# A change to a kernel

A Trainium2 kernel in raw Bass. Each change is traced through the code before it is run; then its result is given, and at the end why.

## The inputs

The reference program's inputs, by name, type and shape:

~~~text
L0_attn_hidden_states: float32 [8, 256, 256]
L0_attn_Wi: float32 [256, 256]
L0_attn_Wf: float32 [256, 256]
L0_attn_Wg: float32 [256, 256]
L0_attn_g_norm_weight: float32 [256]
L0_attn_Wo: float32 [256, 256]
L0_ffn_gate_w: float32 [8, 256]
L0_ffn_router_bias: float32 [8]
L0_ffn_W1: float32 [8, 256, 176]
L0_ffn_W3: float32 [8, 256, 176]
L0_ffn_W2: float32 [8, 176, 256]
L0_ffn_sw1: float32 [352, 256]
L0_ffn_sw3: float32 [352, 256]
L0_ffn_sw2: float32 [256, 352]
L1_attn_Wq: float32 [256, 256]
L1_attn_bq: float32 [256]
L1_attn_Wk: float32 [256, 256]
L1_attn_bk: float32 [256]
L1_attn_Wv: float32 [256, 256]
L1_attn_bv: float32 [256]
L1_attn_Wo: float32 [256, 256]
L1_attn_bo: float32 [256]
L1_ffn_gate_w: float32 [256, 16]
L1_ffn_expert_bias: float32 [16]
L1_ffn_shared_gate_w: float32 [256, 128]
L1_ffn_shared_up_w: float32 [256, 128]
L1_ffn_shared_down_w: float32 [128, 256]
L1_ffn_experts_gate_up: float32 [16, 256, 256]
L1_ffn_experts_down: float32 [16, 128, 256]
~~~

## The kernel

This version passes the check below. Parts that the changes do not touch are left out, as marked.

~~~python
import numpy as np
import concourse.bass as bass
from concourse import mybir
from contextlib import ExitStack
F32 = mybir.dt.float32
F16 = mybir.dt.float16
I32 = mybir.dt.int32
ALU = mybir.AluOpType
ACT = mybir.ActivationFunctionType
AX = mybir.AxisListType
P = 128
D = 256
KD = D // P
R = 8
B, S = 8, 256
BT = S // P
T = B * S
NTT = T // P
GT = 4
NG = NTT // GT
GW = GT * P
EPS = 1e-5
HEADS = 4
HD = D // HEADS
SCORE_SCALE = 0.5
# ... lines 26 to 35 left out
def macaron_kernel(nc, a, out):
    ctx = ExitStack()
    with ctx:
        def sb(name, shape, dt=F32):
            return ctx.enter_context(nc.sbuf_tensor(name, shape, dt))
        def sem(name):
            return ctx.enter_context(nc.semaphore(name))
        X = sb("X", [P, NTT, D])
        XT = sb("XT", [P, KD, T])
        XN = sb("XN", [P, NTT, D])
        ident = sb("ident", [P, P])
# ... lines 47 to 55 left out
        LAYERS = {}
        for n, m in (("f0", MOE0), ("f1", MOE1)):
            w2 = w2_at[:, :].rearrange("p (k e d) -> p k e d", k=len(m.KH), e=m.E)
            LAYERS[n] = dict(
                m=m,
                router=sb(n + "_router", [P, KD, m.E]),
                bias=sb(n + "_bias", [P, m.E]),
# ... lines 63 to 66 left out
                s2=sb(n + "_s2", [P, len(m.KS), D]),
            )
        hw = {n: sb("h_" + n, [P, KD, D]) for n in ("wf", "wi", "wg", "wo")}
        hnorm = sb("h_norm", [P, KD])
        aw = {n: sb("a_" + n, [P, KD, D]) for n in ("wq", "wk", "wv", "wo")}
        abq = sb("a_bq", [P, KD])
        abk = sb("a_bk", [P, KD])
        abv = sb("a_bv", [P, D])
        abo = sb("a_bo", [P, D])
# ... lines 76 to 79 left out
        zeros = sb("zeros", [P, D])
# ... lines 81 to 84 left out
        class Carve:
            def __init__(self):
                self.at = 0
            def __call__(self, *shape, dt=F32, parts=P):
# ... lines 89 to 92 left out
                ap = arena[0:parts, self.at:self.at + cols]
                self.at += cols
                assert self.at <= ARENA, self.at
# ... lines 96 to 122 left out
        shared_at = c.at
# ... lines 124 to 127 left out
        marks_end, c.at = c.at, shared_at
        xs = [c(D) for _ in range(R)]
# ... lines 130 to 133 left out
        ys = [c(D) for _ in range(R)]
        c.at = max(c.at, marks_end)
# ... lines 136 to 147 left out
        g_si = [c(GW) for _ in range(KD)]
        g_t1 = [c(GW) for _ in range(KD)]
        g_o = [c(GW) for _ in range(KD)]
        g_so = [c(GW) for _ in range(KD)]
        g_sq = c(2, KD, GW)
        g_gw = [c(GW) for _ in range(KD)]
        g_ms = c(NTT)
# ... lines 155 to 163 stand in the diff
        xTb = c(2, KD, S)
        mx = [c(2) for _ in range(2)]
        nm = [c(2) for _ in range(2)]
        sm = [c(2) for _ in range(2)]
        ri = [c(2) for _ in range(2)]
        bank = [ctx.enter_context(nc.psum_tensor(f"bank{i}", [P, 512], F32)) for i in range(8)]
        x_rows = nc.dram_tensor("slot_rows", (MOE1.TILES * P, D), F32, kind="Internal").ap()
        y_rows = {n: nc.dram_tensor(n + "_result_rows", (2 * T + L["m"].TILES * P, D), F32, kind="Internal").ap()
# ... lines 172 to 174 left out
        order = [("const", [(ident, a["ident"]), (ones, a["ones"]), (ones16, a["ones16"]),
                            (before16, a["before16"]), (iota, a["iota"]),
                            (tokens16, a["tokens16"]), (spare, a["spare"])])]
        for n in ("f0", "h", "f1", "a"):
            if n in LAYERS:
                L = LAYERS[n]
                order.append((n + "_router", [(L["router"], a[n + "_router"]), (L["bias"], a[n + "_bias"])]))
# ... lines 182 to 190 left out
            else:
                order.append(("a", [(aw[k], a["a_" + k]) for k in aw]
                              + [(abq, a["a_bq"]), (abk, a["a_bk"]), (abv, a["a_bv"]), (abo, a["a_bo"])]))
        for name, parts in order:
            loads[name] = (sem("in_" + name), 16 * len(parts))
        def load_now(eng, name):
            for dst, src in dict(order)[name]:
                full = dst[tuple(slice(None) for _ in dst.shape)]
# ... lines 199 to 205 stand in the diff
        class Count:
            def __init__(self, of, start):
                self.sem, self.start = of, start
            def __call__(self, n):
                return self.sem, self.start + n
        made, left_at = {}, {}
        def count(name, total):
# ... lines 213 to 218 left out
        def stage(number, kind, prev):
            totals = dict(stats=NTT, aggr=NG, stdev=NG, rstd=NG, xn=NTT, xT_psum=NTT, xT=NTT)
            mixes = kind in LAYERS
            lists = {}
            if mixes:
                m = LAYERS[kind]["m"]
                nk, tiles = len(m.KS), m.TILES
                totals |= dict(weighted1=NTT, combined1=NTT, slotted=1, rows_out=16 * 2 * NTT, rl_psum=NG, rl_copied=NG, lg_psum=NG, scored=1,
                               route=ROUTE_STEPS, both=1, pos_psum=1, marks=2, map_psum=1, rows=1, experts=1,
                               up=NG * nk, silu=NG * nk, hid=NG * nk, down=NTT, shared_added=NTT)
                totals |= {k: tiles for k in ("r_xT_psum", "r_xT", "r_up", "r_silu", "r_hid", "r_hT_psum",
                                              "r_hT", "r_down", "r_y")}
                lists = dict(row_in=(R, 16 * tiles // R), y_out=(R, 16 * tiles // R), y_in=(NG, 16 * (1 + KD)))
            elif kind == "h":
                totals |= {k: KD * NG for k in ("f_psum", "i_psum", "g_psum", "keep", "in_", "si", "sq", "t1",
# ... lines 234 to 242 stand in the diff
            return got
        stages, prev = [], None
        for number, kind in enumerate(["f0", "h", "f0", "f1", "a", "f1"]):
            if prev is not None:
                prev["before_attention"] = kind == "a"
            prev = stage(number, kind, prev)
            stages.append(prev)
        out_stored = sem("out_stored")
        def known(j):
            return isinstance(j, int)
        def after(j, n):
            return not known(j) or j >= n
        def rounds(eng, tiles, body, more=0, ahead=None):
            ahead = ahead or (lambda j, n: None)
            ahead(0, 2 * R - 2)
            for j in range(2 * R - 2):
                body(j, j % R, j // R)
            with eng.Fori(1, tiles // R - 1) as i:
                ahead(R * i + R - 2, R)
                for u in range(R - 2, 2 * R - 2):
                    body(R * i + u, u % R, i + u // R)
            ahead(tiles - 2, 2)
            for j in range(tiles - 2, tiles + more):
                body(j, j % R, j // R)
        def sequences(eng, body):
            body(0, 0)
            body(1, 1)
            with eng.Fori(1, B // 2 - 1) as i:
                body(2 * i, 0)
# ... lines 272 to 279 stand in the diff
            x_dram = a["x"].rearrange("(g t p) d -> g p t d", g=NG, p=P)
            def load_x(g):
                sp.dma_start(X[:, g * GT:(g + 1) * GT, :], x_dram[g]).then_inc(x_in[g], 16)
            load_x(0)
            load_now(sp, "const")
            load_x(1)
# ... lines 286 to 292 left out
            sp.dma_start(x_rows.rearrange("(n p) d -> p n d", p=P),
                         zeros[:, :].unsqueeze(1).broadcast_to((P, MOE1.TILES, D))).then_inc(rows_set, 16)
# ... lines 295 to 298 left out
            for n, s in enumerate(stages):
                if not s["mixes"]:
                    continue
                tiles = LAYERS[s["kind"]]["m"].TILES
                sp.wait_ge(*s["rows_out"](16 * 2 * NTT))
                sp.wait_ge(*s["map_psum"](1))
                def load_rows(j, q, r):
                    if after(j, R):
                        sp.wait_ge(*s["r_xT_psum"](j - R + 1))
                    sp.dma_start(xs[q], x_rows[bass.ds(j * P, P), :]).then_inc(s["row_in"][q].sem, 16)
                rounds(sp, tiles, load_rows)
                for q in range(R):
                    sp.wait_ge(*s["y_out"][q](16 * tiles // R))
# ... lines 312 to 323 left out
            for g in range(NG):
                sp.wait_ge(*last["x_new"](GT * (g + 1)))
                sp.dma_start(out_t[g], X[:, g * GT:(g + 1) * GT, :]).then_inc(out_stored, 16)
            sp.wait_ge(out_stored, 16 * NG)
        @block.gpsimd
        def _(pool):
# ... lines 330 to 335 left out
            def copy_sequence(s, b):
                pool.wait_ge(*s["xT"](BT * (b + 1)))
                if b >= 2:
                    pool.wait_ge(*s["v_psum"](b - 1))
                pool.tensor_copy(xTb[:, b % 2], XT[:, :, b * S:(b + 1) * S]).then_inc(s["xTb"].sem, 1)
            for n, s in enumerate(stages):
                if s["kind"] == "a":
                    for b in range(2, B):
# ... lines 344 to 346 left out
                tiles = LAYERS[s["kind"]]["m"].TILES
                pool.wait_ge(*s["slotted"](1))
                for i in range(NTT):
                    for k in range(2):
                        scatter(x_rows, slots[:, k, i:i + 1], XN[:, i, :], s["rows_out"])
                pool.wait_ge(*s["rows"](1))
                for j in range(tiles):
                    pool.wait_ge(*s["r_y"](j + 1))
# ... lines 355 to 365 stand in the diff
                    pool.wait_ge(*s["weighted1"](i + 1))
                    pool.tensor_tensor(X[:, i, :], XN[:, i, :], X[:, i, :], ALU.add).then_inc(s["combined1"].sem, 1)
        @block.scalar
        def _(act):
            act.wait_ge(eps_set, 1)
            def weight(s, g):
# ... lines 372 to 374 left out
                for i in range(GT * g, GT * (g + 1)):
                    act.activation(XN[:, i, :], XN[:, i, :], ACT.Copy,
                                   scale=wts[:, 0, i:i + 1]).then_inc(s["weighted1"].sem, 1)
            def stdev(s, g):
                act.wait_ge(*s["aggr"](g + 1))
                act.activation(sd[:, bass.ds(g * GT, GT)], mv[:, bass.ds(g * GT, GT), 1], ACT.Sqrt,
                               bias=epsc[:, :]).then_inc(s["stdev"].sem, 1)
            def copy_xT(s, g, t, banks=2):
                act.wait_ge(*s["xT_psum"](GT * g + t + 1))
                act.activation(XT[:, :, bass.ds((GT * g + t) * P, P)],
                               bank[t % banks][:, 0:D].rearrange("p (k n) -> p k n", k=KD),
                               ACT.Copy).then_inc(s["xT"].sem, 1)
            def mixture(s):
# ... lines 388 to 390 left out
                def logits(g):
                    act.wait_ge(*s["rl_psum"](g + 1))
                    act.activation(lgT[0:m.E, :], bank[6][0:m.E, :], ACT.Copy).then_inc(s["rl_copied"].sem, 1)
# ... lines 394 to 404 left out
                for g in range(NG):
                    for t in range(GT):
                        copy_xT(s, g, t)
# ... lines 408 to 413 left out
                def xT(j, q, r):
                    act.wait_ge(*s["r_xT_psum"](j + 1))
                    if after(j, 2):
                        act.wait_ge(*s["r_up"](j - 1))
                    act.activation(xsT[q % 2], bank[q % 2][:, 0:D].rearrange("p (k n) -> p k n", k=KD),
                                   ACT.Copy).then_inc(s["r_xT"].sem, 1)
                def silu(j, q, r):
                    act.wait_ge(*s["r_up"](j + 1))
                    if after(j, 2):
                        act.wait_ge(*s["r_hid"](j - 1))
                    act.activation(sg[q % 2][:, 0:m.H], bank[2 + q % 2][:, 0:m.H], ACT.Silu).then_inc(s["r_silu"].sem, 1)
                def y(j, q, r):
                    act.wait_ge(*s["r_down"](j + 1))
                    if after(j, R):
                        act.wait_ge(*s["y_out"][q](16 * r))
                    act.activation(ys[q], bank[6 + q % 2][:, 0:D], ACT.Copy).then_inc(s["r_y"].sem, 1)
                def step(j, q, r):
                    if not known(j) or j < m.TILES:
                        silu(j, q, r)
                    if not known(j) or j + 2 < m.TILES:
                        xT(j + 2, (q + 2) % R, None)
                    if after(j, 2):
                        y(j - 2, (q - 2) % R, r if q >= 2 else r - 1)
# ... lines 437 to 439 left out
            def recurrence(s):
                def first(g):
                    for c in range(KD):
                        n = KD * g + c
                        f, i, gate = (bank[2 + (3 * n + k) % 4][:, :] for k in range(3))
                        act.wait_ge(*s["f_psum"](n + 1))
# ... lines 446 to 448 left out
                        act.activation(g_in[c], f, ACT.Sigmoid, scale=-1.0).then_inc(s["in_"].sem, 1)
                        if g < 2:
                            copy_xT(s, g + 2, 2 * c, banks=1)
                        act.wait_ge(*s["i_psum"](n + 1))
                        act.activation(g_si[c], i, ACT.Sigmoid).then_inc(s["si"].sem, 1)
                        if g < 2:
                            copy_xT(s, g + 2, 2 * c + 1, banks=1)
# ... lines 456 to 461 left out
                        act.activation(g_gw[c], gate, ACT.Copy, scale=hnorm[:, c:c + 1]).then_inc(s["gw"].sem, 1)
                def mean_squares(half):
                    act.wait_ge(*s["ms_psum"](2 * half + 2))
                    act.activation(g_ms[:, 2 * GT * half:2 * GT * (half + 1)], bank[1][:, 2 * GT * half:2 * GT * (half + 1)],
                                   ACT.Sqrt, scale=1.0 / D, bias=epsc[:, :]).then_inc(s["ms"].sem, 1)
# ... lines 467 to 476 left out
                for g in range(NG):
                    stdev(s, g)
                    if g < 2:
                        for t in range(GT):
                            copy_xT(s, g, t, banks=1)
# ... lines 482 to 484 left out
                        mean_squares(0)
                    second(g)
                mean_squares(1)
            def attention(s):
                def copy_group(g):
                    for t in range(GT):
# ... lines 491 to 551 stand in the diff
                copy_group(1)
                sequences(act, step)
                step(B, 0)
            for s in stages:
                if s["mixes"]:
                    mixture(s)
                elif s["kind"] == "h":
# ... lines 559 to 564 left out
        def _(pe):
            loaded(pe, "const")
            def transpose_x(s, g, t, banks=2):
                i = GT * g + t
                pe.wait_ge(*s["xn"](i + 1))
                if i >= banks:
                    pe.wait_ge(*s["xT"](i - banks + 1))
                for k in range(KD):
                    last = pe.transpose(bank[t % banks][:, k * P:(k + 1) * P], XN[:, i, k * P:(k + 1) * P], ident[:, :])
                last.then_inc(s["xT_psum"].sem, 1)
            def mixture(s):
# ... lines 576 to 578 left out
                def logits_back(g):
                    pe.wait_ge(*s["rl_copied"](g + 1))
                    for t in range(GT):
                        i = GT * g + t
                        last = pe.transpose(bank[7][:, i * E:(i + 1) * E], lgT[0:E, t * P:(t + 1) * P], ident[0:E, 0:E])
# ... lines 584 to 601 left out
                def shared_down(g):
                    pe.wait_ge(*s["hid"](nk * (g + 1)))
                    for t in range(GT):
# ... lines 605 to 607 left out
                        for c, kp in enumerate(m.KS):
                            last = pe.matmul(bank[6 + i % 2][:, 0:D], f_HT[g % 3][0:kp, c, t * P:(t + 1) * P],
                                             L["s2"][0:kp, c, :], start=(c == 0), stop=(c == nk - 1))
                        last.then_inc(s["down"].sem, 1)
                def positions():
# ... lines 613 to 616 left out
                    for i in range(NTT):
                        n = NTT - i
                        last = pe.matmul(pos[:, (i + 1) * E:].rearrange("p (t e) -> p t e", e=E), ones16[:, :],
                                         marks[:, i * E:(i + 1) * E].unsqueeze(1).broadcast_to((P, n, E)),
# ... lines 621 to 655 left out
                def experts(j, n):
                    back = 2 if after(j, 2) else 0
# ... lines 658 to 662 left out
                def expert(j, q, ago):
                    at = j - held["first"] if known(j) else (q + ago - held["first"]) % R - ago
# ... lines 665 to 674 left out
                def hid(j, q, r):
# ... lines 676 to 678 left out
                    for k, kp in enumerate(m.KH):
                        last = pe.transpose(bank[4 + q % 2][0:kp, k * P:(k + 1) * P],
                                            hh[q % 2][:, k * P:k * P + kp], ident[:, :])
                    last.then_inc(s["r_hT_psum"].sem, 1)
                def down(j, q, r):
                    e = expert(j, q, 2)
                    pe.wait_ge(*s["r_hT"](j + 1))
                    if after(j, 2):
                        pe.wait_ge(*s["r_y"](j - 1))
                    for k, kp in enumerate(m.KH):
                        last = pe.matmul(bank[6 + q % 2][:, 0:D], hT[q % 2][0:kp, k, :],
                                         L["w2"][k][:, bass.ds(e, 1), :], start=(k == 0), stop=(k == len(m.KH) - 1))
                    last.then_inc(s["r_down"].sem, 1)
                def step(j, q, r):
                    if not known(j) or j < m.TILES:
                        up(j, q, r)
                    if not known(j) or j + 2 < m.TILES:
                        xT(j + 2, (q + 2) % R, r if q < R - 2 else r + 1)
                    if after(j, 1) and (not known(j) or j - 1 < m.TILES):
                        hid(j - 1, (q - 1) % R, None)
                    if after(j, 2):
                        down(j - 2, (q - 2) % R, None)
# ... lines 701 to 704 left out
                rounds(pe, m.TILES, step, more=2, ahead=experts)
            def recurrence(s):
                loaded(pe, "h")
                def transpose_group(g):
                    for t in range(GT):
                        transpose_x(s, g, t, banks=1)
                def project(g):
                    pe.wait_ge(*s["xT"](GT * (g + 1)))
                    for c in range(KD):
                        n = KD * g + c
                        for k, (w, psum) in enumerate((("wf", s["f_psum"]), ("wi", s["i_psum"]), ("wg", s["g_psum"]))):
# ... lines 716 to 722 left out
                            if g < 2 and k < 2:
                                transpose_x(s, g + 2, 2 * c + k, banks=1)
# ... lines 725 to 735 left out
                def project_out(g):
                    pe.wait_ge(*s["t"](KD * (g + 1)))
                    for t in range(GT):
                        i = GT * g + t
                        if i >= 2:
                            pe.wait_ge(*s["x_new"](i - 1))
                        for c in range(KD):
                            last = pe.matmul(bank[6 + t % 2][:, 0:D], g_t[:, g % 2, c, t * P:(t + 1) * P], hw["wo"][:, c, :],
                                             start=(c == 0), stop=(c == KD - 1))
                        last.then_inc(s["o_psum"].sem, 1)
# ... lines 746 to 754 left out
            def attention(s):
                loaded(pe, "a")
                def transpose_group(g):
                    for t in range(GT):
                        transpose_x(s, g, t, banks=1)
                def project(b, w, psum):
                    for c in range(KD):
                        for k in range(KD):
                            last = pe.matmul(bank[1][:, c * S:(c + 1) * S], aw[w][:, k, c * P:(c + 1) * P],
                                             XT[:, k, bass.ds(b * S, S)], start=(k == 0), stop=(k == KD - 1))
                    last.then_inc(psum.sem, 1)
                def queries(b):
                    pe.wait_ge(*s["xT"](BT * (b + 1)))
                    if after(b, 1):
# ... lines 769 to 775 stand in the diff
                    if after(b, 3):
                        pe.wait_ge(*s["x_new"](BT * (b - 2)))
                    for t in range(BT):
                        for k in range(KD):
# ... lines 780 to 848 stand in the diff
                transpose_group(1)
                values(0, 0)
                sequences(pe, step)
                step(B, 0)
            for s in stages:
                if s["mixes"]:
# ... lines 855 to 860 left out
        def _(dve):
            def x_tile(g, t):
                return X[:, bass.ds(GT * g + t, 1), :].rearrange("p a d -> p (a d)")
            def combine(s, g):
                dve.wait_ge(*s["y_in"][g](16 * (1 + KD)))
                for i in range(GT * g, GT * (g + 1)):
                    dve.wait_ge(*s["combined1"](i + 1))
                    x = X[:, i, :].rearrange("p (k d) -> p k d", k=KD)
                    dve.scalar_tensor_tensor(x, XT[:, :, i * P:(i + 1) * P], wts[:, 1, i:i + 1], x,
                                             ALU.mult, ALU.add).then_inc(s["x_new"].sem, 1)
            def moments(s, g):
                if s["prev"] is None:
                    dve.wait_ge(x_in[g], 16)
                else:
                    if s["prev"]["mixes"]:
                        combine(s["prev"], g)
                    dve.wait_ge(*s["prev"]["x_new"](GT * (g + 1)))
                for i in range(GT * g, GT * (g + 1)):
                    dve.bn_stats(st[:, i, :], X[:, i, :]).then_inc(s["stats"].sem, 1)
# ... lines 880 to 883 left out
            def normalise(s, g):
                span = slice(GT * g, GT * (g + 1))
                dve.wait_ge(*s["stdev"](g + 1))
                dve.reciprocal(rs[:, span], sd[:, span]).then_inc(s["rstd"].sem, 1)
                dve.wait_ge(*s["rstd"](g + 1))
                for i in range(GT * g, GT * (g + 1)):
                    dve.tensor_scalar(XN[:, i, :], X[:, i, :], mv[:, i, 0:1], rs[:, i:i + 1],
                                      ALU.subtract, ALU.mult).then_inc(s["xn"].sem, 1)
# ... lines 892 to 894 left out
            def mixture(s):
# ... lines 896 to 908 left out
                def over_experts(ap):
                    return ap.unsqueeze(2).broadcast_to((P, NTT, E))
                def choices():
                    dve.wait_ge(*s["scored"](1))
                    loaded(dve, s["kind"] + "_router")
                    chain(dve.tensor_tensor(sel, score, L["bias"][:, :].unsqueeze(1).broadcast_to((P, NTT, E)), ALU.add))
                    number = numbers.unsqueeze(1).broadcast_to((P, NTT, E))
                    for k in range(2):
                        top = f_top[:, k, :]
                        chain(dve.tensor_reduce(top, sel, AX.X, ALU.max))
                        chain(dve.tensor_tensor(tmp, sel, over_experts(top), ALU.is_equal))
                        chain(dve.scalar_tensor_tensor(tmp, number, float(E), tmp, ALU.subtract, ALU.mult))
                        chain(dve.tensor_reduce(f_sum, tmp, AX.X, ALU.min))
                        chain(dve.tensor_scalar(f_sum, f_sum, float(E), None, ALU.add))
                        chain(dve.tensor_tensor(oh[k], number, over_experts(f_sum), ALU.is_equal))
                        if k == 0:
                            chain(dve.scalar_tensor_tensor(sel, oh[0], -BIG, sel, ALU.mult, ALU.add))
                    chain(dve.memset(f_m16[:, NTT * E:(NTT + 1) * E], 0.0))
                    dve.tensor_tensor(f_m16[:, 0:NTT * E].rearrange("p (t e) -> p t e", e=E), oh[0], oh[1],
                                      ALU.add).then_inc(s["both"].sem, 1)
                def weights():
                    for k in range(2):
                        chain(dve.tensor_tensor(tmp, oh[k], score, ALU.mult))
                        chain(dve.tensor_reduce(f_top[:, k, :], tmp, AX.X, ALU.add))
                    chain(dve.tensor_tensor(f_sum, f_top[:, 0, :], f_top[:, 1, :], ALU.add))
                    if s["kind"] == "f0":
                        chain(dve.tensor_scalar(f_sum, f_sum, 1e-12, None, ALU.max))
                    else:
                        chain(dve.tensor_scalar(f_sum, f_sum, 1e-20, None, ALU.add))
                    chain(dve.reciprocal(f_sum, f_sum))
                    for k in range(2):
                        chain(dve.scalar_tensor_tensor(wts[:, k, :], f_top[:, k, :], 0.5, f_sum, ALU.mult, ALU.mult))
# ... lines 941 to 980 left out
                def rows():
# ... lines 982 to 989 left out
                    dve.tensor_tensor(f_rows[:, 0:NT], full, empty, ALU.add).then_inc(s["rows"].sem, 1)
                def shared_hidden(first, end):
                    for n in range(first, end):
# ... lines 993 to 997 left out
                        dve.tensor_tensor(f_HT[g % 3][0:kp, c, :], f_sg[n % 2][0:kp, :], bank[4 + n % 2][0:kp, :],
                                          ALU.mult).then_inc(s["hid"].sem, 1)
                def shared_add(g):
                    for t in range(GT):
                        i = GT * g + t
                        dve.wait_ge(*s["down"](i + 1))
                        dve.scalar_tensor_tensor(X[:, i, :], bank[6 + i % 2][:, 0:D], 0.5, X[:, i, :],
                                                 ALU.mult, ALU.add).then_inc(s["shared_added"].sem, 1)
# ... lines 1006 to 1026 left out
                weights()
# ... lines 1028 to 1031 left out
                def hid(j, q, r):
                    dve.wait_ge(*s["r_silu"](j + 1))
                    if after(j, 2):
                        dve.wait_ge(*s["r_hT_psum"](j - 1))
                    dve.tensor_tensor(hh[q % 2][:, 0:m.H], sg[q % 2][:, 0:m.H], bank[2 + q % 2][:, m.H:2 * m.H],
                                      ALU.mult).then_inc(s["r_hid"].sem, 1)
                def hidT(j, q, r):
                    dve.wait_ge(*s["r_hT_psum"](j + 1))
                    if after(j, 2):
# ... lines 1041 to 1044 left out
                def step(j, q, r):
                    if after(j, 1):
                        hidT(j - 1, (q - 1) % R, None)
                    if not known(j) or j < NT:
                        hid(j, q, r)
                rounds(dve, NT, step, more=1)
            def recurrence(s):
                def front(g):
                    for c in range(KD):
                        n = KD * g + c
                        dve.wait_ge(*s["si"](n + 1))
                        dve.tensor_tensor(g_t1[c], g_si[c], bank[2 + (3 * n + 1) % 4][:, :], ALU.mult).then_inc(s["t1"].sem, 1)
                        dve.wait_ge(*s["t1"](n + 1))
                        dve.tensor_tensor(g_t1[c], g_t1[c], g_in[c], ALU.mult).then_inc(s["t2"].sem, 1)
                        dve.wait_ge(*s["t2"](n + 1))
                        for b in range(GW // S):
                            seq = slice(b * S, (b + 1) * S)
                            last = dve.tensor_tensor_scan(g_o[c][:, seq], g_keep[c][:, seq], g_t1[c][:, seq], 0.0,
                                                          ALU.mult, ALU.add)
                        last.then_inc(s["scan"].sem, 1)
                def back(g):
                    for c in range(KD):
                        n = KD * g + c
                        dve.wait_ge(*s["so"](n + 1))
                        dve.tensor_tensor(g_so[c], g_o[c], g_so[c], ALU.mult).then_inc(s["t3"].sem, 1)
                        dve.wait_ge(*s["t3"](n + 1))
                        dve.wait_ge(*s["gw"](n + 1))
                        if g >= 2:
                            dve.wait_ge(*s["o_psum"](GT * (g - 1)))
                        dve.tensor_tensor(g_t[:, g % 2, c, :], g_so[c], g_gw[c], ALU.mult).then_inc(s["t"].sem, 1)
                def scales(half):
                    span = slice(2 * GT * half, 2 * GT * (half + 1))
                    dve.wait_ge(*s["ms"](half + 1))
                    dve.reciprocal(g_rms[:, span], g_ms[:, span]).then_inc(s["rms"].sem, 1)
                    dve.wait_ge(*s["rms"](half + 1))
                def add_out(s, g):
                    for i in range(GT * g, GT * (g + 1)):
                        dve.wait_ge(*s["o_psum"](i + 1))
                        dve.scalar_tensor_tensor(X[:, i, :], bank[6 + i % 2][:, 0:D], g_rms[:, i:i + 1], X[:, i, :],
                                                 ALU.mult, ALU.add).then_inc(s["x_new"].sem, 1)
# ... lines 1085 to 1089 left out
                for g in range(NG):
# ... lines 1091 to 1095 left out
                    back(g)
# ... lines 1097 to 1099 left out
            def attention(s):
                loaded(dve, "a")
                def rest(s, g):
                    normalise(s, g)
                    span = slice(GT * g, GT * (g + 1))
                    dve.wait_ge(*s["xn"](GT * (g + 1)))
                    dve.tensor_tensor(X[:, span, :], X[:, span, :], abo[:, :].unsqueeze(1).broadcast_to((P, GT, D)),
                                      ALU.add).then_inc(s["bo"].sem, 1)
# ... lines 1108 to 1137 stand in the diff
                    for t in range(BT):
# ... lines 1139 to 1155 stand in the diff
                moments(s, 0)
                moments(s, 1)
# ... lines 1158 to 1164 stand in the diff
                step(B, 0)
            for s in stages:
                if s["mixes"]:
                    mixture(s)
                elif s["kind"] == "h":
                    recurrence(s)
                else:
# ... lines 1172 to 1174 left out
def constants():
    k = np.arange(P)
    return {
        "ident": np.eye(P, dtype=np.float32),
# ... lines 1179 to 1181 left out
        "iota": np.broadcast_to(k.astype(np.float32), (P, P)).copy(),
# ... lines 1183 to 1185 left out
def kernel(**inputs):
# ... lines 1187 to 1196 left out
    arrays = dict(constants())
    arrays["x"] = np.ascontiguousarray(v["L0_attn_hidden_states"].reshape(T, D))
    f0, f1, h, at = "L0_ffn_", "L1_ffn_", "L0_attn_", "L1_attn_"
    arrays["f0_router"] = on_partitions(v[f0 + "gate_w"].T)
    arrays["f0_bias"] = np.broadcast_to(v[f0 + "router_bias"], (P, MOE0.E)).copy()
# ... lines 1202 to 1207 left out
    arrays["f1_bias"] = np.broadcast_to(v[f1 + "expert_bias"], (P, MOE1.E)).copy()
# ... lines 1209 to 1216 left out
    for n in ("q", "k", "v", "o"):
        arrays["a_w" + n] = on_partitions(v[at + "W" + n])
    arrays["a_bq"] = np.ascontiguousarray(v[at + "bq"].reshape(KD, P).T)
    arrays["a_bk"] = np.ascontiguousarray(v[at + "bk"].reshape(KD, P).T)
    arrays["a_bv"] = np.broadcast_to(v[at + "bv"], (P, D)).copy()
    arrays["a_bo"] = np.broadcast_to(v[at + "bo"], (P, D)).copy()
# ... lines 1223 to 1225 left out
    out = nc.dram_tensor("out_x", (T, D), F32, kind="ExternalOutput").ap()
    macaron_kernel(nc, args, out)
    r = _run(nc, [{"in_" + n: x for n, x in arrays.items()}], core_ids=[0])
    return r.results[0]["out_x"].reshape(B, S, D)
~~~

## The check

Each version is built for the chip and then run in the instruction-level simulator with its race detector on. The run must end, and the outputs must be finite and agree with the reference within bounds. A version can fail by a data race, a semaphore race, a deadlock, NaN or inf, wrong values, a read of memory that it has not written, or a refusal by the build. The simulator fills memory that was never written with NaN and refuses most reads of bytes that still belong to an earlier tile. The race detector takes semaphore waits and drains, with what follows from them, as order. Queue order serves between TensorE's matmuls and transposes, except in the row-tile case below; on another engine it does not order a compute instruction's write after an earlier compute instruction's read, whatever the distance. It also counts as data races, when nothing orders them, two engines on one PSUM bank and 32-partition quadrant, reads included; two matmuls from different row tiles of one tiling mode into one bank and quadrant; and two Pool instructions in which different Q7 cores both read or both write the same 16 partitions, the cores being counted from each operand's start partition. A wait on an engine's compute instruction covers its earlier compute instructions. Most reads of SBUF or PSUM bytes last written under another tensor's name are refused, padding included.

## Change 1, to the kernel above

~~~diff
--- before.py
+++ after.py
@@ -155,9 +155,9 @@
         g_rms = c(NTT)
         g_t = c(2, KD, GW)
         c = Carve()
-        qz = c(2, HEADS, S)
+        qT = c(2, KD, S)
         kT = c(2, KD, S)
-        vz = c(2, BT, KD * 2 * P)
+        vv = c(2, BT, D)
         pm = [c(2, S) for _ in range(2)]
         pT = [c(2, S) for _ in range(2)]
         fT = c(2, KD, S)
@@ -199,7 +199,6 @@
                 eng.dma_start(full, src).then_inc(loads[name][0], 16)
         def loaded(eng, name):
             eng.wait_ge(*loads[name])
-        zero_q = sem("zero_q")
         eps_set = sem("eps_set")
         zeros_set = sem("zeros_set")
         rows_set = sem("rows_set")
@@ -234,9 +233,9 @@
                                                 "t2", "scan", "gw", "so", "t3", "t")}
                 totals |= dict(ms_psum=NG, ms=NG // 2, rms=NG // 2, o_psum=NTT)
             else:
-                totals |= dict(q_psum=B, q=B * HEADS, k_psum=B, k=B * KD, xTb=B, v_psum=B, v=2 * B,
-                               f_psum=B * HEADS, fT=B * KD, o_psum=B, bo=NG, exp=B * 2 * HEADS, pm=B * 2 * HEADS)
-                totals |= {k: B * HEADS for k in ("s_psum", "mx", "nm", "ri", "pT_psum", "pT")}
+                totals |= dict(q_psum=B, q=B * KD, k_psum=B, k=B * KD, xTb=B, v_psum=B, v=B, s_psum=B * KD,
+                               f_psum=B * KD, fT=B * KD, o_psum=B, bo=NG, exp=B * 2 * HEADS, pm=B * 2 * HEADS)
+                totals |= {k: B * HEADS for k in ("mx", "nm", "ri", "pT_psum", "pT")}
             got = {k: count(k, n) for k, n in totals.items()}
             got |= {k: [count(f"{k}{q}", n) for q in range(copies)] for k, (copies, n) in lists.items()}
             got |= dict(kind=kind, prev=prev, mixes=mixes, before_attention=False, x_new=count(f"x_new{number % 2}", NTT))
@@ -272,8 +271,8 @@
                 body(2 * i + 1, 1)
             body(B - 2, 0)
             body(B - 1, 1)
-        def back(b, h, n):
-            return (b, h - n) if h >= n else (b - 1, h - n + HEADS)
+        def before(b, c):
+            return (b, c - 1) if c else (b - 1, KD - 1)
         block = ctx.enter_context(nc.Block())
         @block.sync
         def _(sp):
@@ -355,11 +354,6 @@
                     scatter(y_rows[s["kind"]], f_rows[:, j:j + 1], ys[j % R], s["y_out"][j % R])
                 pool.wait_ge(*s["shared_added"](NTT))
                 for i in range(NTT):
-                    if s["before_attention"] and i == 2 * GT:
-                        for q in range(R):
-                            pool.wait_ge(*s["y_out"][q](16 * tiles // R))
-                        pool.memset(qz, 0.0).then_inc(zero_q, 1)
-                        pool.memset(vz, 0.0).then_inc(zero_q, 1)
                     if s["before_attention"] and i == 3 * GT:
                         copy_sequence(stages[n + 1], 0)
                         copy_sequence(stages[n + 1], 1)
@@ -491,61 +485,56 @@
                         copy_xT(s, g, t, banks=1)
                 def queries(b, side):
                     act.wait_ge(*s["q_psum"](b + 1))
-                    for h in range(HEADS):
-                        c, p = h // 2, h % 2
-                        r = slice(p * HD, (p + 1) * HD)
-                        act.activation(qz[r, side, h, :], bank[1][r, c * S:(c + 1) * S], ACT.Identity,
-                                       bias=abq[r, c:c + 1]).then_inc(s["q"].sem, 1)
+                    for c in range(KD):
+                        act.activation(qT[:, side, c, :], bank[1][:, c * S:(c + 1) * S], ACT.Identity,
+                                       bias=abq[:, c:c + 1]).then_inc(s["q"].sem, 1)
                 def keys(b, side):
                     act.wait_ge(*s["k_psum"](b + 1))
                     for c in range(KD):
                         act.activation(kT[:, side, c, :], bank[1][:, c * S:(c + 1) * S], ACT.Identity,
                                        bias=abk[:, c:c + 1]).then_inc(s["k"].sem, 1)
-                def exps(b, h):
-                    n = HEADS * b + h
-                    act.wait_ge(*s["nm"](n + 1))
-                    if after(b, 1) or h >= 2:
-                        act.wait_ge(*s["pT_psum"](n - 1))
-                    for q in range(BT):
-                        act.activation(pm[h % 2][:, q, :], bank[2 + h % 2][:, q * S:(q + 1) * S], ACT.Exp,
-                                       scale=SCORE_SCALE, bias=nm[h % 2][:, q:q + 1],
-                                       accum_out=sm[h % 2][:, q:q + 1]).then_inc(s["exp"].sem, 1)
-                def copy_pT(b, h):
-                    n = HEADS * b + h
-                    act.wait_ge(*s["pT_psum"](n + 1))
-                    if after(b, 1) or h >= 2:
-                        act.wait_ge(*s["f_psum"](n - 1))
-                    act.activation(pT[h % 2], bank[4 + h % 2][:, :].rearrange("p (k n) -> p k n", k=2),
-                                   ACT.Copy).then_inc(s["pT"].sem, 1)
-                def features(b, h, side):
-                    act.wait_ge(*s["f_psum"](HEADS * b + h + 1))
-                    act.activation(fT[:, side, h // 2, :], bank[6][:, (h // 2) * S:(h // 2 + 1) * S],
-                                   ACT.Copy).then_inc(s["fT"].sem, 1)
+                def exps(b, c):
+                    for h in range(2):
+                        n = HEADS * b + 2 * c + h
+                        act.wait_ge(*s["nm"](n + 1))
+                        if after(b, 1) or c:
+                            act.wait_ge(*s["pT_psum"](n - 1))
+                        for q in range(BT):
+                            act.activation(pm[h][:, q, :], bank[2 + h][:, q * S:(q + 1) * S], ACT.Exp,
+                                           scale=SCORE_SCALE, bias=nm[h][:, q:q + 1],
+                                           accum_out=sm[h][:, q:q + 1]).then_inc(s["exp"].sem, 1)
+                def copy_pT(b, c):
+                    for h in range(2):
+                        act.wait_ge(*s["pT_psum"](HEADS * b + 2 * c + h + 1))
+                        if after(b, 1) or c:
+                            act.wait_ge(*s["f_psum"](KD * b + c))
+                        act.activation(pT[h], bank[4 + h][:, :].rearrange("p (k n) -> p k n", k=2),
+                                       ACT.Copy).then_inc(s["pT"].sem, 1)
+                def features(b, c, side):
+                    act.wait_ge(*s["f_psum"](KD * b + c + 1))
+                    act.activation(fT[:, side, c, :], bank[6][:, c * S:(c + 1) * S], ACT.Copy).then_inc(s["fT"].sem, 1)
                 def step(b, side):
-                    for h in range(HEADS):
+                    for c in range(KD):
                         if not known(b) or b < B:
-                            exps(b, h)
-                        if h == 0 and (not known(b) or b + 1 < B):
+                            exps(b, c)
+                        if c == 0 and (not known(b) or b + 1 < B):
                             queries(b + 1, 1 - side)
-                        if h == 1 and (not known(b) or b + 1 < B):
+                        if c == 1 and (not known(b) or b + 1 < B):
                             keys(b + 1, 1 - side)
-                        pb, ph = back(b, h, 2)
-                        if after(b, 1) or h >= 2:
-                            if not known(b) or pb < B:
-                                copy_pT(pb, ph)
-                        pb, ph = back(b, h, 3)
-                        if (after(b, 1) or h >= 3) and ph % 2 and (not known(b) or pb < B):
-                            features(pb, ph, side if h >= 3 else 1 - side)
-                        if known(b) and (b, h) == (0, 0):
+                        pb, pc = before(b, c)
+                        if (after(b, 1) or c) and (not known(b) or pb < B):
+                            copy_pT(pb, pc)
+                            features(pb, pc, side if c else 1 - side)
+                        if known(b) and (b, c) == (0, 0):
                             stdev(s, 3)
                         if known(b) and b < 2:
-                            copy_xT(s, 2 + b, h, banks=1)
+                            copy_xT(s, 2 + b, 2 * c, banks=1)
+                            copy_xT(s, 2 + b, 2 * c + 1, banks=1)
                 for g in range(NG):
                     weight(s["prev"], g)
                 stdev(s, 0)
                 stdev(s, 1)
                 copy_group(0)
-                act.wait_ge(zero_q, 2)
                 queries(0, 0)
                 keys(0, 0)
                 stdev(s, 2)
@@ -769,7 +758,7 @@
                         pe.wait_ge(*s["k"](KD * b))
                     project(b, "wq", s["q_psum"])
                 def keys(b):
-                    pe.wait_ge(*s["q"](HEADS * (b + 1)))
+                    pe.wait_ge(*s["q"](KD * (b + 1)))
                     project(b, "wk", s["k_psum"])
                 def values(b, side):
                     pe.wait_ge(*s["xTb"](b + 1))
@@ -780,69 +769,71 @@
                             last = pe.matmul(bank[7][:, t * D:(t + 1) * D], xTb[:, side, k, t * P:(t + 1) * P],
                                              aw["wv"][:, k, :], start=(k == 0), stop=(k == KD - 1))
                     last.then_inc(s["v_psum"].sem, 1)
-                def scores(b, h, side):
-                    n = HEADS * b + h
-                    if h == 0:
+                def scores(b, c, side):
+                    if c == 0:
                         pe.wait_ge(*s["k"](KD * (b + 1)))
-                    if after(b, 1) or h >= 2:
-                        pe.wait_ge(*s["exp"](BT * (n - 1)))
+                    if after(b, 1) or c:
+                        pe.wait_ge(*s["exp"](BT * (HEADS * b + 2 * c)))
                     for q in range(BT):
-                        last = pe.matmul(bank[2 + h % 2][:, q * S:(q + 1) * S], qz[:, side, h, q * P:(q + 1) * P],
-                                         kT[:, side, h // 2, :], start=True, stop=True)
+                        for h in range(2):
+                            r = slice(h * HD, (h + 1) * HD)
+                            last = pe.matmul(bank[2 + h][:, q * S:(q + 1) * S], qT[r, side, c, q * P:(q + 1) * P],
+                                             kT[r, side, c, :], start=True, stop=True)
                     last.then_inc(s["s_psum"].sem, 1)
-                def transpose_weights(b, h):
-                    n = HEADS * b + h
-                    pe.wait_ge(*s["pm"](BT * (n + 1)))
-                    if after(b, 1) or h >= 2:
-                        pe.wait_ge(*s["pT"](n - 1))
+                def transpose_weights(b, c):
+                    for h in range(2):
+                        n = HEADS * b + 2 * c + h
+                        pe.wait_ge(*s["pm"](BT * (n + 1)))
+                        if after(b, 1) or c:
+                            pe.wait_ge(*s["pT"](n - 1))
+                        for k in range(BT):
+                            for q in range(BT):
+                                last = pe.transpose(bank[4 + h][:, k * S + q * P:k * S + (q + 1) * P],
+                                                    pm[h][:, q, k * P:(k + 1) * P], ident[:, :])
+                        last.then_inc(s["pT_psum"].sem, 1)
+                def features(b, c, side):
+                    pe.wait_ge(*s["pT"](HEADS * b + 2 * c + 2))
+                    if c == 0:
+                        pe.wait_ge(*s["v"](b + 1))
+                    if after(b, 1) or c:
+                        pe.wait_ge(*s["fT"](KD * b + c))
                     for k in range(BT):
-                        for q in range(BT):
-                            last = pe.transpose(bank[4 + h % 2][:, k * S + q * P:k * S + (q + 1) * P],
-                                                pm[h % 2][:, q, k * P:(k + 1) * P], ident[:, :])
-                    last.then_inc(s["pT_psum"].sem, 1)
-                def features(b, h, side):
-                    n = HEADS * b + h
-                    pe.wait_ge(*s["pT"](n + 1))
-                    if h == 0:
-                        pe.wait_ge(*s["v"](2 * (b + 1)))
-                    if h % 2 == 0 and (after(b, 1) or h):
-                        pe.wait_ge(*s["fT"](KD * b + h // 2))
-                    for k in range(BT):
-                        last = pe.matmul(bank[6][:, (h // 2) * S:(h // 2 + 1) * S],
-                                         vz[:, side, k, h * P:(h + 1) * P], pT[h % 2][:, k, :],
-                                         start=(h % 2 == 0 and k == 0), stop=(h % 2 == 1 and k == BT - 1))
+                        for h in range(2):
+                            at = (2 * c + h) * HD
+                            last = pe.matmul(bank[6][h * HD:(h + 1) * HD, c * S:(c + 1) * S], vv[:, side, k, at:at + HD],
+                                             pT[h][:, k, :], start=(k == 0), stop=(k == BT - 1))
                     last.then_inc(s["f_psum"].sem, 1)
                 def project_out(b, side):
                     pe.wait_ge(*s["fT"](KD * (b + 1)))
                     if not known(b) or b + 2 < B:
-                        pe.wait_ge(*s["v"](2 * (b + 3)))
+                        pe.wait_ge(*s["v"](b + 3))
+                    else:
+                        pe.wait_ge(*s["x_new"](BT * b))
                     for t in range(BT):
                         for c in range(KD):
                             last = pe.matmul(bank[7][:, t * D:(t + 1) * D], fT[:, side, c, t * P:(t + 1) * P],
                                              aw["wo"][:, c, :], start=(c == 0), stop=(c == KD - 1))
                     last.then_inc(s["o_psum"].sem, 1)
                 def step(b, side):
-                    for h in range(HEADS):
+                    for c in range(KD):
                         here = not known(b) or b < B
                         ahead = not known(b) or b + 1 < B
                         if here:
-                            scores(b, h, side)
-                        if ahead and h == 0:
+                            scores(b, c, side)
+                        if ahead and c == 0:
                             queries(b + 1)
-                        if ahead and h == 1:
+                        if ahead and c == 1:
                             keys(b + 1)
-                        if ahead and h == 2:
                             values(b + 1, 1 - side)
-                        pb, ph = back(b, h, 2)
-                        if (after(b, 1) or h >= 2) and (not known(b) or pb < B):
-                            transpose_weights(pb, ph)
-                        pb, ph = back(b, h, 3)
-                        if (after(b, 1) or h >= 3) and (not known(b) or pb < B):
-                            features(pb, ph, side if h >= 3 else 1 - side)
-                        if h == 3 and after(b, 1):
+                        pb, pc = before(b, c)
+                        if (after(b, 1) or c) and (not known(b) or pb < B):
+                            transpose_weights(pb, pc)
+                            features(pb, pc, side if c else 1 - side)
+                        if c == 1 and after(b, 1):
                             project_out(b - 1, 1 - side)
                         if known(b) and b < 2:
-                            transpose_x(s, 2 + b, h, banks=1)
+                            transpose_x(s, 2 + b, 2 * c, banks=1)
+                            transpose_x(s, 2 + b, 2 * c + 1, banks=1)
                 transpose_group(0)
                 queries(0)
                 keys(0)
@@ -1108,30 +1099,26 @@
                 def values(b, side):
                     dve.wait_ge(*s["v_psum"](b + 1))
                     if after(b, 2):
-                        dve.wait_ge(*s["f_psum"](HEADS * (b - 1)))
-                    for p in range(2):
-                        dve.tensor_tensor(
-                            vz[:, side].rearrange("p t (c n) -> p t c n", c=KD)[:, :, :, p * (P + HD):p * (P + HD) + HD],
-                            bank[7][:, :].rearrange("p (t c h d) -> p t c h d", t=BT, c=KD, h=2)[:, :, :, p, :],
-                            abv[:, :].rearrange("p (c h d) -> p c h d", c=KD, h=2)[:, :, p, :]
-                            .unsqueeze(1).broadcast_to((P, BT, KD, HD)), ALU.add).then_inc(s["v"].sem, 1)
-                def maxima(b, h):
-                    n = HEADS * b + h
-                    dve.wait_ge(*s["s_psum"](n + 1))
-                    dve.tensor_reduce(mx[h % 2], bank[2 + h % 2][:, :].rearrange("p (q n) -> p q n", q=BT),
-                                      AX.X, ALU.max).then_inc(s["mx"].sem, 1)
-                    dve.wait_ge(*s["mx"](n + 1))
-                    if after(b, 1) or h >= 2:
-                        dve.wait_ge(*s["exp"](BT * (n - 1)))
-                    dve.tensor_scalar(nm[h % 2], mx[h % 2], -SCORE_SCALE, None, ALU.mult).then_inc(s["nm"].sem, 1)
-                def weights(b, h):
-                    n = HEADS * b + h
-                    dve.wait_ge(*s["exp"](BT * (n + 1)))
-                    dve.reciprocal(ri[h % 2], sm[h % 2]).then_inc(s["ri"].sem, 1)
-                    dve.wait_ge(*s["ri"](n + 1))
-                    for q in range(BT):
-                        dve.tensor_scalar(pm[h % 2][:, q, :], pm[h % 2][:, q, :], ri[h % 2][:, q:q + 1], None,
-                                          ALU.mult).then_inc(s["pm"].sem, 1)
+                        dve.wait_ge(*s["f_psum"](KD * (b - 1)))
+                    dve.tensor_tensor(vv[:, side], bank[7][:, :].rearrange("p (t d) -> p t d", t=BT),
+                                      abv[:, :].unsqueeze(1).broadcast_to((P, BT, D)), ALU.add).then_inc(s["v"].sem, 1)
+                def maxima(b, c):
+                    dve.wait_ge(*s["s_psum"](KD * b + c + 1))
+                    for h in range(2):
+                        n = HEADS * b + 2 * c + h
+                        dve.tensor_reduce(mx[h], bank[2 + h][:, :].rearrange("p (q n) -> p q n", q=BT),
+                                          AX.X, ALU.max).then_inc(s["mx"].sem, 1)
+                        dve.wait_ge(*s["mx"](n + 1))
+                        dve.tensor_scalar(nm[h], mx[h], -SCORE_SCALE, None, ALU.mult).then_inc(s["nm"].sem, 1)
+                def weights(b, c):
+                    for h in range(2):
+                        n = HEADS * b + 2 * c + h
+                        dve.wait_ge(*s["exp"](BT * (n + 1)))
+                        dve.reciprocal(ri[h], sm[h]).then_inc(s["ri"].sem, 1)
+                        dve.wait_ge(*s["ri"](n + 1))
+                        for q in range(BT):
+                            dve.tensor_scalar(pm[h][:, q, :], pm[h][:, q, :], ri[h][:, q:q + 1], None,
+                                              ALU.mult).then_inc(s["pm"].sem, 1)
                 def add_out(b):
                     dve.wait_ge(*s["o_psum"](b + 1))
                     dve.wait_ge(*s["bo"](NG))
@@ -1139,17 +1126,14 @@
                         x = X[:, bass.ds(BT * b + t, 1), :].rearrange("p a d -> p (a d)")
                         dve.tensor_tensor(x, bank[7][:, t * D:(t + 1) * D], x, ALU.add).then_inc(s["x_new"].sem, 1)
                 def step(b, side):
-                    for h in range(HEADS):
-                        if h == 3 and (not known(b) or b + 1 < B):
+                    for c in range(KD):
+                        if not known(b) or b < B:
+                            maxima(b, c)
+                            weights(b, c)
+                        if c == 1 and (not known(b) or b + 1 < B):
                             values(b + 1, 1 - side)
-                        if not known(b) or b < B:
-                            maxima(b, h)
-                        pb, ph = back(b, h, 1)
-                        if (after(b, 1) or h >= 1) and (not known(b) or pb < B):
-                            weights(pb, ph)
-                        if known(b) and (b, h) == (0, 0):
+                        if known(b) and (b, c) == (0, 0):
                             moments(s, 3)
-                        if known(b) and (b, h) == (0, 1):
                             rest(s, 3)
                     if after(b, 1):
                         add_out(b - 1)
@@ -1158,7 +1142,6 @@
                 rest(s, 0)
                 rest(s, 1)
                 moments(s, 2)
-                dve.wait_ge(zero_q, 2)
                 values(0, 0)
                 rest(s, 2)
                 sequences(dve, step)
~~~

### Trace

1. Hunks in order.
 - Carve: `qz`, 2·4·256 = 2048 columns, becomes `qT`, 1024. `vz`, 2048, becomes `vv`, 1024. Everything after them moves down in `arena`.
 - `zero_q` goes.
 - Totals: q=16, v=8, s_psum=16, f_psum=16. The counts `mx`, `nm`, `ri`, `pT_psum` and `pT` stay at 32.
 - `back` becomes `before`.
 - Pool: loses its `y_out` waits and two memsets.
 - ACT: `queries`, `exps`, `copy_pT`, `features` and `step` work per pair c; its `zero_q` wait goes.
 - PE: scores use 64 rows into banks 2 and 3. Features use 64 output partitions in bank 6. `project_out` gains an else branch; `step` is per pair.
 - DVE: `values`, `maxima`, `weights`, `step`; its `zero_q` wait goes.

2. Arena. New columns: qT 0–1023, kT 1024–2047, vv 2048–3071, pm 3072–4095, pT 4096–5119, fT 5120–6143, xTb 6144–7167. The old end of xTb was 9216, so this carve shrinks.
 Can a scatter still read `ys` when attention writes there, now that Pool's `y_out` waits are gone? SP still runs `sp.wait_ge(*s["y_out"][q](16 * tiles // R))` for all eight q. The loads behind `y_in` are in omitted lines after it. They read the result rows, and DVE `combine` waits for `y_in[g]` before `moments`. The first ACT write to qT waits q_psum, behind xT, xn, stdev, aggr and that `combine`. Pool's xTb copy waits xT(2), on the same chain. The printed lines show no exposed write.

3. Are all bytes of the new buffers written before reading? The memsets served padding. ACT writes `qT[:, side, c, :]` on all 128 partitions for c=0,1. DVE writes `vv[:, side]` whole, from all 512 columns of bank 7. Scores wait `k(KD*(b+1))`, and `k` increments come after `q` on ACT. Features wait `v(b+1)`. No padding is read any more, and no `zero_q` wait remains in any hunk.

4. Scores operands. For h=1 both operands are rows 64–127 of chunk c, K=64, output 128 partitions. Stationary and moving start at the same partition, and 64 is a legal row position. Do two row tiles meet in one bank and quadrant? `bank[2 + h]` sends rows 0–63 to bank 2 and rows 64–127 to bank 3, for both q, so never. Each is a single matmul with start=True, so clearing bits over the bank leaves the q=0 data intact. The increment sits on q=1, h=1; the Trainium skill's TensorE page says matmuls complete in program order, and the check lets that wait cover earlier ones. Closed.

5. Features. `bank[6][h * HD:(h + 1) * HD, c * S:...]` has M=64 at start partition 0 or 64, K=128. The order is k0h0 start, k0h1 start, k1h0, k1h1. Does h1's start clear h0's bits? The PSUM page of the Trainium skill confines the clear to the quadrants written: 0–1 against 2–3. Pair c=1's start clears pair c=0's bits, but that group has ended and ACT has copied it: `fT(KD*b+c)`. Head 2c+h reads vv columns (2c+h)·64 and lands at partition 64h of chunk c, matching the rows of `wo`.

6. Softmax buffers, pair (b,c), n=4b+2c+h.
 - Banks 2 and 3: scores wait `exp(2*(4b+2c))`, all earlier heads. At (0,1) this is exp(4); at (3,0), exp(24). DVE's reduction of a bank ends before its nm, and ACT reads that bank after nm. DVE may reduce bank 3 while ACT reads bank 2, which are different banks.
 - `nm[h]`, whose explicit exp wait vanished: s_psum follows the exp wait on PE, so the old readers are done. `mx[h]` closes too, since exp implies the earlier nm.
 - `pm[h]`, `sm[h]`: exps wait pT_psum(n-1), the transpose of head n-2, itself behind pm of n-2. That also orders the next `ri[h]` write after its old readers.
 - Banks 4 and 5: transposes wait pT(n-1). `pT[h]`: the copy waits f_psum(2b+c), the preceding pair.

7. Double-buffered operands. ACT `queries(b+1)` overwrites the side last read by scores(b-1); exps(b,0) came first on ACT and needed s_psum(2b+1), which covers them. Keys follow exps(b,1). DVE values(b) waits f_psum(2(b-1)), so features(b-2) are finished. ACT writes `fT` for b after f_psum of (b,0), issued by PE after project_out(b-2). Closed.

8. Bank 7.
 - values(1) has no explicit wait. PE issues it after scores(0,1), which needs exp(4), hence nm, hence DVE past values(0,0). values(2) follows scores(1,1), behind nm of (1,0), after DVE values(1).
 - project_out(0), step 1, waits v(3), the reader of values(2). values(3), step 2, waits x_new(2).
 - Middle: project_out(3), step 4, waits v(6); values(6), step 5, waits x_new(8), add_out(3).
 - End: project_out(5) waits v(8), project_out(6) waits x_new(12), project_out(7) waits x_new(14). Each is the add_out just before.

9. Deadlock, step 0.
 - PE: scores(0,0), queries(1), transposes of tiles 8 and 9. Tile 9 waits xT(9).
 - ACT: exps(0,0), queries(1), stdev(3), then copies of 8 and 9. stdev(3) needs aggr(4).
 - DVE: maxima and weights (0,0), moments(3), rest(3). weights needs only exps(0,0). moments(3) needs Pool's combined1 for tiles 12–15, after copy_sequence 0 and 1, which need xT(2) and xT(4), both from group 0. rest(3) needs stdev(3), which ACT reaches.
 - c=1: PE scores(0,1), keys(1) on q(4), values(1) on xTb(2), transposes of pair (0,0) on pm(2) and pm(4). ACT exps(0,1) needs pT_psum(1) and (2); they arrive. PE features(0,0) needs pT(2), copied after exps(0,1) and keys(1). No cycle.

10. Deadlock, middle (b=3) and last.
 - c=0: PE scores(3,0), queries(4), transposes (2,1), whose pm came from DVE in step 2. ACT exps(3,0) then runs, copies pT, and PE features(2,1) follows.
 - c=1: scores, keys(4), values(4) on x_new(4), transposes and features (3,0), project_out(2) on v(5). DVE values(4) waits f_psum(6), met at c=0, and v_psum(5), met before project_out. add_out(2) comes afterwards.
 - Step 8: PE handles (7,1) at c=0; (8,0) is skipped by `pb < B`; project_out(7) follows. ACT matches. DVE does only add_out(7).

11. Counts. q 8·2, k 8·2, s_psum and f_psum 8·2, v 8·1, mx, nm, ri, pT_psum and pT 32, exp and pm 64. The increments match the totals, so the starts of later stages stay right.

12. Weighing. No fault is found on any printed path. The riskiest new access is the half-row scores pair running side by side on the array; `bank[2 + h]` closes it by keeping each row tile in its own bank. Next is writing `arena` without Pool's `y_out` waits, closed by SP's own waits ahead of `y_in`, with part of that path in omitted lines. The forecast is a pass.

Verdict before the run: it passes the check (chance of passing: 86 in 100).

### Result

The version passed the check.

## Why change 1 passed

A near version failed with a data race:

~~~text
PsumBankConflict: PSUM bank conflict (core 0): PE WRITE(bank7) and the earlier DVE READ(bank7) both use PSUM bank 7, partitions 0-31, and nothing orders them: the earlier instruction is DVE instruction #1140 and engine PE is only synchronized with DVE instructions through #1138.
Prior Instruction I-11301 : DVE TensorTensor out=[dt.float32@X_set+3328:[[4096, 128], [1, 256]]] in=[dt.float32@bank7_set+256:[[512, 128], [1, 256]], dt.float32@X_set+3328:[[4096, 128], [1, 256]]] op=AluOpType.add  update:S[x_new0]++1
[cut]
~~~

From that version to this one:

~~~diff
--- before.py
+++ after.py
@@ -808,4 +808,6 @@
                     if not known(b) or b + 2 < B:
                         pe.wait_ge(*s["v"](b + 3))
+                    else:
+                        pe.wait_ge(*s["x_new"](BT * b))
                     for t in range(BT):
                         for c in range(KD):
~~~

The easiest place to break was the last output projection. In `step(8)`, PE runs `project_out(7)` and writes bank 7, which DVE's `add_out(6)` reads. The added `pe.wait_ge(*s["x_new"](BT * b))` becomes x_new(14) there and covers both of those reads.

The near version lacks only the `else` branch. Its message names DVE #1140 reading `bank7_set+256` into `X_set+3328`. 3328/256 = 13, so this is tile 13, the second tile of `add_out(6)`. The PE write is therefore likely `project_out(7)`. PE knew DVE only through #1138, likely the last `pm` scaling of pair (7,1), since DVE issues `add_out` after `weights`.

In the kernel before the change, DVE ran `weights` one head late. `weights(7,3)` came in `step(8)`, after `add_out(6)`, so PE's `pm` wait in `transpose_weights` carried the order. The new `step` runs `weights(b, c)` before `add_out(b - 1)`, which removes that cover.

`project_out(6)` is still covered by `pm` of pair (7,0), which follows `add_out(5)`. The rule is in the check and the message: two engines on one PSUM bank and quadrant need an order, reads included. The Trainium skill's PSUM page says the same.

On a chip. No chip run of this version is shown, and a pass in the simulator leaves that open.

The trace in hindsight. The forecast was right. Step 8 decided it: it gives x_new(14) for `project_out(7)`. One sentence there is false: "Each is the add_out just before". `project_out(5)` waits v(8), the DVE reader of `values(7)`; only `project_out(6)` and `project_out(7)` wait on x_new(12) and x_new(14). Step 8 also did not see that the change itself made the last wait necessary, and step 12 ranked the score pair and the arena above it. Step 2 rested partly on left-out loads behind `y_in`; the pass settles that doubt for the simulator, as it does the row-tile placement of step 4, the output partitions in bank 6 of step 5 and the deadlock walk of steps 9 and 10.

To carry over. When a software pipeline's lag is shortened, recheck in the final drain trip each PSUM bank reuse that was ordered only by a later instruction on the reader's engine; here the last projection into bank 7 needed its own wait on the preceding `add_out`.
